# A change to a kernel

A Trainium2 kernel in raw Bass. Each change is traced through the code before it is run; then its result is given, and at the end why.

## The inputs

From the reference program:

~~~python
kernel_name = 'mk_seq_postln_d2_jaxref_r8_9a7290'
~~~

The reference program's inputs, by name, type and shape:

~~~text
L0_attn_hidden_states: float32 [8, 512, 128]
L0_attn_Wq: float32 [128, 1024]
L0_attn_Wk: float32 [128, 1024]
L0_attn_Wv: float32 [128, 1024]
L0_attn_Wo: float32 [1024, 128]
L0_attn_rel_bias_table: float32 [32, 16]
L0_ffn_gate_W: float32 [128, 8]
L0_ffn_gate_b: float32 [8]
L0_ffn_W1: float32 [8, 128, 256]
L0_ffn_b1: float32 [8, 256]
L0_ffn_W2: float32 [8, 256, 128]
L0_ffn_b2: float32 [8, 128]
L0_ffn_ln_gamma: float32 [128]
L0_ffn_ln_beta: float32 [128]
L1_attn_qkv_w: float32 [128, 384]
L1_attn_qkv_b: float32 [384]
L1_attn_qn_scale: float32 [8]
L1_attn_qn_bias: float32 [8]
L1_attn_kn_scale: float32 [8]
L1_attn_kn_bias: float32 [8]
L1_attn_ttt_gate: float32 [128, 512]
L1_attn_ttt_val: float32 [128, 512]
L1_attn_ttt_proj: float32 [512, 128]
L1_attn_proj_w: float32 [128, 128]
L1_attn_proj_b: float32 [128]
L1_ffn_norm_weight: float32 [128]
L1_ffn_router_weight: float32 [16, 128]
L1_ffn_router_bias: float32 [16]
L1_ffn_fc1_weight: float32 [16, 512, 128]
L1_ffn_fc1_bias: float32 [16, 512]
L1_ffn_fc2_weight: float32 [16, 128, 512]
L1_ffn_fc2_bias: float32 [16, 128]
~~~

## The kernel

This version passes the check below. Parts that the changes do not touch are left out, as marked.

~~~python
from contextlib import ExitStack
import math
import numpy as np
import concourse.bass as bass
from concourse import mybir
from concourse.alu_op_type import AluOpType as ALU
F32 = mybir.dt.float32
F32R = mybir.dt.float32r
BF16 = mybir.dt.bfloat16
I32 = mybir.dt.int32
U32 = mybir.dt.uint32
ACT = mybir.ActivationFunctionType
AX = mybir.AxisListType
P = 128
D = 128
BATCH, SEQ = 8, 512
N_TOK = BATCH * SEQ
TILES = N_TOK // P
CHUNKS = N_TOK // 512
HEADS, D_KV = 16, 64
# ... lines 21 to 32 left out
class Core:
# ... lines 34 to 37 left out
    def sem(self, name):
        self.n += 1
        self.semaphores.append(self.nc.alloc_semaphore(f"{name}_{self.n}"))
        return self.semaphores[-1]
# ... lines 42 to 45 left out
    def sb(self, stack, name, shape, dt=F32):
        self.n += 1
        return stack.enter_context(self.nc.sbuf_tensor(f"{name}_{self.n}", shape, dt))
# ... lines 49 to 51 left out
def prepare(core, ins, keep):
    nc = core.nc
    x, ident, wo, bias = (keep[k] for k in ("x", "ident", "wo", "bias"))
# ... lines 55 to 58 left out
    keep["x_in"], keep["bias_in"], keep["wo_in"] = x_in, bias_in, wo_in = tuple(core.sem(n) for n in names)
    with ExitStack() as st:
        whole = [core.sb(st, n, [P, HEADS * D_KV]) for n in ("wq", "wk", "wv")]
        onehot = core.sb(st, "onehot", [BUCKETS, 2 * SEQ])
        table = core.sb(st, "table", [BUCKETS, HEADS])
        line = core.sb(st, "line", [HEADS, 2 * SEQ])
        line_ps = [core.ps(st, f"line_ps{i}", [HEADS, SEQ]) for i in range(2)]
        names = ("b_in", "zeroed", "line_done", "line_copied", "line_out", "w_hi_ready")
        b_in, zeroed, line_done, line_copied, line_out, w_hi_ready = (core.sem(n) for n in names)
        w_in = [core.sem(f"w_in{i}") for i in range(3)]
        block = st.enter_context(nc.Block())
        @block.sync
        def _(sp):
            sp.dma_start(onehot[:, :], ins["relpos_onehot"]).then_inc(b_in, 16)
            sp.dma_start(table[:, :], ins["L0_attn_rel_bias_table"]).then_inc(b_in, 16)
            for i, name in enumerate(("Wq", "Wk", "Wv")):
# ... lines 75 to 79 left out
            for h in range(HEADS):
                src = bass.AP(bias_line.tensor, h * 2 * SEQ, [[1, P], [1, BIAS_W]])
                sp.dma_start(bias[:, h, :], src).then_inc(bias_in, 16)
            for half in range(2):
                sp.dma_start(wo[half * D_KV:(half + 1) * D_KV, :, :], ins["L0_attn_Wo"].rearrange("(h p) d -> p h d", p=D_KV)).then_inc(wo_in, 16)
# ... lines 85 to 110 left out
def transpose_tokens(core, src, dst, ident):
    nc = core.nc
    with ExitStack() as st:
        bank = [core.ps(st, f"tt{i}", [P, 4, P]) for i in range(4)]
        turn_done, by_act, by_dve = core.sem("tt_done"), core.sem("tt_by_act"), core.sem("tt_by_dve")
        block = st.enter_context(nc.Block())
        @block.tensor
        def _(pe):
            for c in range(CHUNKS):
# ... lines 120 to 123 left out
                mm.then_inc(turn_done, 1)
        @block.scalar
        def _(act):
            for c in range(0, CHUNKS, 2):
                act.wait_ge(turn_done, c + 1)
                act.copy(dst[:, c * 512:(c + 1) * 512], bank[c % 4][:, :, :].rearrange("p a b -> p (a b)")).then_inc(by_act, 1)
        @block.vector
        def _(dve):
            for c in range(1, CHUNKS, 2):
                dve.wait_ge(turn_done, c + 1)
                dve.tensor_copy(dst[:, c * 512:(c + 1) * 512], bank[c % 4][:, :, :].rearrange("p a b -> p (a b)")).then_inc(by_dve, 1)
def transpose_parts(core, src, parts, ident):
    nc = core.nc
    hi, lo = parts
    with ExitStack() as st:
        bank = [core.ps(st, f"tp{i}", [P, 4, P]) for i in range(4)]
        turn_done, hi_ready, lo_ready = core.sem("tp_done"), core.sem("tp_hi"), core.sem("tp_lo")
        block = st.enter_context(nc.Block())
        @block.tensor
        def _(pe):
            for c in range(CHUNKS):
# ... lines 145 to 148 left out
                mm.then_inc(turn_done, 1)
        @block.scalar
        def _(act):
            for c in range(CHUNKS):
                act.wait_ge(turn_done, c + 1)
                act.copy(hi[:, c * 512:(c + 1) * 512], flat(bank[c % 4][:, :, :])).then_inc(hi_ready, 1)
        @block.vector
        def _(dve):
            for c in range(CHUNKS):
                dve.wait_ge(hi_ready, c + 1)
                dve.tensor_tensor(lo[:, c * 512:(c + 1) * 512], flat(bank[c % 4][:, :, :]), hi[:, c * 512:(c + 1) * 512].bitcast(F32),
                                  ALU.subtract).then_inc(lo_ready, 1)
PASSES = ((0, 0), (0, 1), (1, 0))
def attention(core, keep):
    nc = core.nc
    x, ident, wo, bias = (keep[k] for k in ("x", "ident", "wo", "bias"))
    wq, wk, wv = keep["wq_parts"], keep["wk_parts"], keep["wv_parts"]
    x_in, bias_in, wo_in = keep["x_in"], keep["bias_in"], keep["wo_in"]
    QT = SEQ // P
    PAIRS = HEADS // 2
    STEPS = PAIRS * BATCH
    GROUP = 4
    GW = GROUP * D_KV
    with ExitStack() as st:
        two = lambda name, shape, dt=F32: [core.sb(st, f"{name}{i}", shape, dt) for i in range(2)]
        rows = core.sb(st, "rows", [P, QT, D])
        xT = two("xT", [P, SEQ], F32R)
        q, k = ([two(f"{n}_{i}", [P, SEQ], F32R) for i in range(2)] for n in "qk")
        prob = [two(f"prob_{i}", [P, QT, SEQ]) for i in range(2)]
# ... lines 178 to 193 stand in the diff
                step(r, 0, r, False)
            with eng.Fori(1, BATCH - 1) as b:
                for r in range(PAIRS):
                    step(PAIRS * b + r, b, r, False)
            for r in range(PAIRS):
                step(STEPS - PAIRS + r, BATCH - 1, r, True)
            for r in range(2):
                step(STEPS + r, BATCH, r, True)
        is_step = lambda s: not isinstance(s, int) or 0 <= s < STEPS
        after = lambda s, n: not isinstance(s, int) or s >= n
# ... lines 204 to 234 stand in the diff
                pe.wait_ge(staged, b + 1)
                for j in range(QT):
                    mm = pe.transpose(misc_ps[0][:, tile_of(j)], rows[:, j, :], ident[:, :])
                mm.then_inc(x_turned, 1)
            def project(to, w, r):
                for n, (u, v) in enumerate(PASSES):
                    mm = pe.matmul(to[:, :], wide(w[u], r), xT[v][:, :], start=(n == 0), stop=(n == 2))
                mm.then_inc(qk_done, 1)
            def make_values(b, n, m):
                group, first = n // 2, n % 2 * 2
                for t in range(2):
                    for i, (u, v) in enumerate(PASSES):
                        mm = pe.matmul(misc_ps[m][:, t * GW:(t + 1) * GW], xT[u][:, tile_of(first + t)], wv[v][:, group * GW:(group + 1) * GW],
                                       start=(i == 0), stop=(i == 2))
                mm.then_inc(val_done, 1)
            def scores(s, p, i):
                if i == 0:
                    pe.wait_ge(qk_lo, 2 * s + 2)
                if after(s, 1) or i >= 1:
                    pe.wait_ge(scored, 8 * s + 2 * i)
                for n, (u, v) in enumerate(PASSES):
                    for a in range(2):
                        mm = pe.matmul(score_ps[a][:, :], q[p][u][head(a), tile_of(i)], k[p][v][head(a), :], start=(n == 0), stop=(n == 2))
                mm.then_inc(score_done, 1)
# ... lines 259 to 265 stand in the diff
                    mm = pe.transpose(turn_ps[g % 2][:, tile_of(t)], prob[p][a][:, t, tile_of(c)], ident[:, :])
                mm.then_inc(turn_done, 1)
            def context(back, r, a):
                if after(back, 1) or a:
                    pe.wait_ge(ctx_ready, 2 * back + a)
                if a == 0 and r % 2 == 0:
                    pe.wait_ge(val_lo, (back - r) + r + 2)
                for c in range(QT):
                    pe.wait_ge(turned_lo, 8 * back + QT * a + c + 1)
                    for n in range(2):
                        mm = pe.matmul(ctx_ps[:, :], val[r // 2 % 2][:, c, r % 2 * 2 + a, :], probT[n][:, c, :],
                                       start=(c == 0 and n == 0), stop=(c == QT - 1 and n == 1))
# ... lines 278 to 288 stand in the diff
                now, turns, sums = is_step(s), after(s, 1) and is_step(back), after(s, 2) and is_step(earlier)
                br = (r - 1) % PAIRS
                if now:
                    scores(s, p, 0)
                if turns:
                    turn(back, 1 - p, 0)
                    turn(back, 1 - p, 1)
                if now:
                    for n, m in value_pairs(r):
                        make_values(b, n, m)
                    if r == PAIRS - 1 and not last:
                        turn_rows(b + 1)
                if sums:
                    add_head(earlier, b if r >= 2 else b - 1, (r - 2) % PAIRS, 1)
                if now:
                    scores(s, p, 1)
                if turns:
                    turn(back, 1 - p, 2)
                    turn(back, 1 - p, 3)
                if now and not (last and r == PAIRS - 1):
                    if r == PAIRS - 1:
                        pe.wait_ge(x_lo, b + 2)
                    elif r == PAIRS - 2:
                        pe.wait_ge(val_lo, PAIRS * b + PAIRS)
                    else:
                        pe.wait_ge(val_lo, PAIRS * b + r + 1)
                    project(misc_ps[1], wq, (r + 1) % PAIRS)
                    project(misc_ps[0], wk, (r + 1) % PAIRS)
                if now:
                    scores(s, p, 2)
                if turns:
# ... lines 320 to 322 left out
                if now:
                    scores(s, p, 3)
                if turns:
                    turn(back, 1 - p, 6)
                    turn(back, 1 - p, 7)
                    if isinstance(s, int) and s == 1:
# ... lines 329 to 332 left out
            pe.wait_ge(x_lo, 1)
# ... lines 334 to 337 left out
        def _(act):
            def copy_rows(b):
                act.wait_ge(x_turned, b + 1)
                act.copy(xT[0][:, :], misc_ps[0][:, :]).then_inc(x_hi, 1)
            def copy_qk(s, p, j):
                act.wait_ge(qk_done, 2 * s + j + 1)
                if j == 0 and after(s, 2):
                    act.wait_ge(score_done, QT * (s - 1))
                act.copy((q, k)[j][p][0][:, :], misc_ps[1 - j][:, :]).then_inc(qk_hi, 1)
            def copy_values(b, n, m):
                group = 4 * b + n // 2
                act.wait_ge(val_done, PAIRS * b + n + 1)
                if after(group, 2):
                    act.wait_ge(ctx_done, 4 * (group - 1))
                first = n % 2 * 2
                act.copy(val[n // 2 % 2][:, first:first + 2, :, 0:D_KV], misc_ps[m][:, :].rearrange("p (t h d) -> p t h d", t=2, h=GROUP)).then_inc(val_hi, 1)
            def turn(back, g):
                act.wait_ge(turn_done, 8 * back + g + 1)
                if g % QT == 0 and (g or after(back, 1)):
                    act.wait_ge(ctx_done, 2 * back + g // QT)
                act.copy(probT[0][:, g % QT, :], turn_ps[g % 2][:, :]).then_inc(turned_hi, 1)
            def copy_context(back, a):
                act.wait_ge(ctx_done, 2 * back + a + 1)
                if after(back, 1):
                    act.wait_ge(sum_done, 2 * back + a - 1)
                act.copy(ctxT[a][:, :], ctx_ps[:, :]).then_inc(ctx_ready, 1)
            def exps(s, p, i, a):
                act.wait_ge(scored, 8 * s + 2 * i + a + 1)
                act.activation(prob[p][a][:, i, :], prob[p][a][:, i, :], ACT.Exp, bias=negmax[p][:, i, a:a + 1], scale=-1.0,
                               accum_out=total[p][:, i, a:a + 1]).then_inc(exp_done, 1)
            def step(s, b, r, last):
                p, back, earlier = r % 2, s - 1, s - 2
                now, turns, sums = is_step(s), after(s, 1) and is_step(back), after(s, 2) and is_step(earlier)
# ... lines 371 to 377 stand in the diff
                            turn(back, 2 * i + a)
                        if now:
                            exps(s, p, i, a)
                    if now and i == 0:
                        for n, m in value_pairs(r):
                            copy_values(b, n, m)
                        if r == PAIRS - 1 and not last:
                            copy_rows(b + 1)
                    if now and i == 1 and not (last and r == PAIRS - 1):
                        copy_qk(s + 1, 1 - p, 0)
                        copy_qk(s + 1, 1 - p, 1)
                if now:
                    exps(s, p, 2, 0)
                    exps(s, p, 2, 1)
                if turns:
                    copy_context(back, 0)
                    turn(back, 4)
                    turn(back, 5)
                for a in range(2):
                    if turns:
                        turn(back, 6 + a)
                    if now:
# ... lines 400 to 405 left out
        def _(dve):
            def rest_of_rows(b):
                dve.wait_ge(x_hi, b + 1)
                dve.tensor_tensor(xT[1][:, :], misc_ps[0][:, :], xT[0][:, :].bitcast(F32), ALU.subtract).then_inc(x_lo, 1)
            def rest_of_qk(s, p, j):
                dve.wait_ge(qk_hi, 2 * s + j + 1)
                t = (q, k)[j][p]
                dve.tensor_tensor(t[1][:, :], misc_ps[1 - j][:, :], t[0][:, :].bitcast(F32), ALU.subtract).then_inc(qk_lo, 1)
            def rest_of_values(b, n, m):
                dve.wait_ge(val_hi, PAIRS * b + n + 1)
                first = n % 2 * 2
                t = val[n // 2 % 2][:, first:first + 2, :, :]
                dve.tensor_tensor(t[:, :, :, D_KV:], misc_ps[m][:, :].rearrange("p (t h d) -> p t h d", t=2, h=GROUP), t[:, :, :, 0:D_KV].bitcast(F32),
                                  ALU.subtract).then_inc(val_lo, 1)
            def score(s, p, i, a, h):
                if a == 0:
                    dve.wait_ge(score_done, QT * s + i + 1)
                    dve.memset(carrier[0:1, i:i + 1], 0.0)
                first = i * P
                dve.tensor_tensor_reduce(prob[p][a][:, i, :], score_ps[a][:, :], bias[:, h, first:first + SEQ][:, ::-1], -1.0, 3.0e38,
                                         ALU.add, ALU.min, negmax[p][:, i, a:a + 1]).then_inc(scored, 1)
# ... lines 427 to 442 stand in the diff
                        score(s, p, i, 1, 2 * r + 1)
                    if turns:
                        rest_of_turn(back, 2 * i)
                        rest_of_turn(back, 2 * i + 1)
                    if i == 0:
                        if now:
                            for n, m in value_pairs(r):
# ... lines 450 to 468 stand in the diff
                if now:
                    score(s, p, 3, 0, 2 * r)
                    score(s, p, 3, 1, 2 * r + 1)
# ... lines 472 to 485 stand in the diff
    ORDER = (0, 1, 3, 2)
    with ExitStack() as st:
        sq = [core.sb(st, f"ln_sq{i}", [P, G, D]) for i in range(2)]
        tot, var = core.sb(st, "ln_tot", [P, TILES]), core.sb(st, "ln_var", [P, TILES])
        std, inv = core.sb(st, "ln_std", [P, TILES]), core.sb(st, "ln_inv", [P, TILES])
        summed, meaned, centred, last_centred, squared, var_ready, var_eps, std_ready, inv_ready, scaled = (core.sem("ln_" + n) for n in (
            "summed", "meaned", "centred", "last_centred", "squared", "var_ready", "var_eps", "std_ready", "inv_ready", "scaled"))
        block = st.enter_context(nc.Block())
        tiles = [slice(g * G, (g + 1) * G) for g in range(GROUPS)]
        wide = lambda v, g: v[:, tiles[g]].unsqueeze(2).to_broadcast([P, G, D])
        @block.vector
        def _(dve):
            for g in range(GROUPS):
                dve.tensor_reduce(tot[:, tiles[g]], src[:, tiles[g], :], AX.X, ALU.add).then_inc(summed, 1)
                dve.wait_ge(summed, g + 1)
                dve.tensor_scalar(tot[:, tiles[g]], tot[:, tiles[g]], 1.0 / D, None, ALU.mult).then_inc(meaned, 1)
            dve.wait_ge(meaned, GROUPS)
            dve.tensor_tensor(dst[:, tiles[3], :], src[:, tiles[3], :], wide(tot, 3), ALU.subtract).then_inc(last_centred, 1)
            for k, g in enumerate(ORDER):
                dve.wait_ge(squared, k + 1)
                dve.tensor_reduce(var[:, tiles[g]], sq[k % 2][:, :, :], AX.X, ALU.add).then_inc(var_ready, 1)
# ... lines 507 to 509 left out
            dve.reciprocal(inv[:, :], std[:, :]).then_inc(inv_ready, 1)
            dve.wait_ge(inv_ready, 1)
            dve.wait_ge(centred, 2)
            for g in (0, 1):
                dve.tensor_tensor(dst[:, tiles[g], :], dst[:, tiles[g], :], wide(inv, g), ALU.mult).then_inc(scaled, 1)
        @block.scalar
        def _(act):
            for k, g in enumerate(ORDER):
# ... lines 518 to 526 left out
            act.wait_ge(inv_ready, 1)
            for t in range(3 * G, 4 * G):
                act.activation(dst[:, t, :], dst[:, t, :], ACT.Copy, scale=inv[:, t:t + 1])
        @block.gpsimd
        def _(pool):
# ... lines 532 to 535 left out
            pool.wait_ge(inv_ready, 1)
            pool.tensor_tensor(dst[:, tiles[2], :], dst[:, tiles[2], :], wide(inv, 2), ALU.mult).then_inc(scaled, 1)
def steps(eng, step, total, lag, peel, period=2):
    for n in range(peel):
        step(n, n % period)
    with eng.Fori(peel // period, total // period) as i:
        for p in range(period):
            step(period * i + p, p)
    for n in range(total, total + lag):
# ... lines 545 to 548 left out
def gates_0(core, ins, keep):
    nc = core.nc
    xT, hot, top = keep["xT"], keep["hot"], keep["top"]
    with ExitStack() as st:
# ... lines 553 to 557 left out
        logits_done, did, exp_done, rank_ready = (core.sem(n) for n in ("logits_done", "did", "exp_done", "rank_ready"))
        block = st.enter_context(nc.Block())
        over = lambda v: v.unsqueeze(2).to_broadcast([P, TILES, E_0])
        along = lambda v: v[:, :].unsqueeze(1).to_broadcast([P, TILES, E_0])
# ... lines 562 to 572 left out
        def _(act):
            act.wait_ge(did, 3)
            act.activation(w[:, :, :], w[:, :, :], ACT.Exp).then_inc(exp_done, 1)
        @block.vector
        def _(dve):
# ... lines 578 to 587 left out
            dve.wait_ge(exp_done, 1)
            then(dve.tensor_reduce(m[:, :], w[:, :, :], AX.X, ALU.add))
            then(dve.reciprocal(r[:, :], m[:, :]))
# ... lines 591 to 603 left out
def places_0(core, keep):
    nc = core.nc
    hot, top, source, weight, expert, home = (keep[k] for k in ("hot", "top", "source", "weight", "expert", "home"))
    R, S, K = 2, SLOT_TILES, SLOT_GROUPS
    with ExitStack() as st:
        ones, before = core.sb(st, "ones", [P, P]), core.sb(st, "before", [P, P])
        token, lane, tile_no = core.sb(st, "token", [P, TILES]), core.sb(st, "lane", [P, P]), core.sb(st, "tile_no", [P, S])
        carry_t, carry_e = core.sb(st, "carry_t", [P, R * E_0, TILES]), core.sb(st, "carry_e", [P, R, E_0])
        total, run, slot = (core.sb(st, n, [P, R * E_0, TILES]) for n in ("total", "run", "slot"))
# ... lines 613 to 621 left out
        ones_ready, const_ready, counted, did, tiled, weighed, turned_back = (core.sem(n) for n in (
# ... lines 623 to 626 left out
        def _(pool):
# ... lines 628 to 639 left out
            for i in range(R):
                pool.wait_ge(tiled, i + 1)
                pool.tensor_tensor(what[i][:, :, 1, :], in_tile[i][:, :, :], top[:, i, :].unsqueeze(2).to_broadcast([P, TILES, S]),
# ... lines 643 to 659 left out
        def _(dve):
# ... lines 661 to 670 left out
            then(dve.tensor_copy(apart(total), by_expert(total_ps)))
            dve.wait_ge(const_ready, CONSTS)
            then(dve.tensor_tensor_scan(flat(run[:, :, :]), flat(carry_t[:, :, :]), flat(total[:, :, :]), 0.0, ALU.mult, ALU.add))
# ... lines 674 to 690 left out
            for i in range(R):
                then(dve.tensor_tensor(in_tile[i][:, :, :], high[:, i, :].unsqueeze(2).to_broadcast([P, TILES, S]),
                                       tile_no[:, :].unsqueeze(1).to_broadcast([P, TILES, S]), ALU.is_equal))
                dve.tensor_tensor(in_lane[i][:, :, :], low[:, i, :].unsqueeze(2).to_broadcast([P, TILES, P]),
                                  lane[:, :].unsqueeze(1).to_broadcast([P, TILES, P]), ALU.is_equal).then_inc(tiled, 1)
# ... lines 696 to 709 left out
def experts_0(core, keep, i):
# ... lines 711 to 714 left out
    IN_W, OUT_W = table.shape[1], result.shape[1]
    G, F, RING = PAIR, H_0 // P, 4
    GROUPS = SLOT_GROUPS
    with ExitStack() as st:
# ... lines 719 to 722 left out
        one, spare = core.sb(st, "one", [P, 1]), core.sb(st, "spare", [P, RING])
# ... lines 724 to 726 left out
        (one_ready, ids_ready, x_turned, x_ready, rest_ready, h_done, hs_ready, h_turned, hT_ready, y_done, y_ready, row_ready) = (core.sem(n) for n in names)
        gathered, sent = [core.sem(f"gathered{j}") for j in range(RING)], [core.sem(f"sent{j}") for j in range(RING)]
# ... lines 729 to 744 left out
        def _(pool):
            pool.memset(one[:, :], 1.0).then_inc(one_ready, 1)
            pool.wait_ge(one_ready, 1)
            if i == 0:
                pool.wait_ge(keep["x_out"], 16)
            def step(n, p):
                if not live(n):
                    return
                if again(n, RING):
                    pool.wait_ge(x_turned, n - RING + 1)
                    pool.wait_ge(rest_ready, n - RING + 1)
                pool.tensor_copy(ids[p][:, :], source[:, i, bass.ds(G * n, G)]).then_inc(ids_ready, 1)
                pool.wait_ge(ids_ready, n + 1)
                pool.tensor_tensor(spare[:, p:p + 1], one[:, :], one[:, :], ALU.mult)
                for g in range(G):
                    pool.indirect_dma_start(out=xg[p][:, g, :], out_offset=None, in_=table,
                                            in_offset=bass.IndirectOffsetOnAxis(ap=ids[p][:, g:g + 1], axis=0)).then_inc(gathered[p], 16)
            run(pool, step)
        @block.tensor
        def _(pe):
            if i == 0:
                pe.wait_ge(keep["w_in"], 96)
            def step(n, p):
                if live(n):
# ... lines 769 to 773 left out
                    mm.then_inc(x_turned, 1)
# ... lines 775 to 806 left out
        def _(act):
            def step(n, p):
                if live(n):
                    act.wait_ge(x_turned, n + 1)
# ... lines 811 to 824 left out
        def _(dve):
            if i == 0:
                dve.wait_ge(keep["w_in"], 96)
            def step(n, p):
                m, q = n - 1, (p - 1) % 2
                if live(m):
# ... lines 831 to 834 left out
                    dve.tensor_tensor(hs[q][:, :, :], h_ps[q][:, :].rearrange("p (g h) -> p g h", g=G),
                                      b1[:, bass.ds(e, 1), :].to_broadcast([P, G, H_0]), ALU.add).then_inc(hs_ready, 1)
                m, q, r = n - 3, (p - 1) % 2, (p - 3) % RING
                if live(m):
# ... lines 839 to 842 left out
                    dve.tensor_tensor(y[q][:, :, :], y_ps[q][:, 0:G * D].rearrange("p (g d) -> p g d", g=G),
                                      b2[:, bass.ds(e, 1), :].to_broadcast([P, G, D]), ALU.add).then_inc(y_ready, 1)
# ... lines 845 to 850 left out
                    for g in range(G):
                        last = dve.scalar_tensor_tensor(row[r][:, g, OUT_W - D:], y[q][:, g, :], weight[:, i, bass.ds(G * m + g, 1)],
                                                        rest[r][:, g, :], ALU.mult, ALU.add)
                    last.then_inc(row_ready, 1)
            run(dve, step)
        @block.sync
        def _(sp):
            def step(n, p):
                m, r = n - 3, (p - 3) % RING
                if live(m):
                    sp.wait_ge(row_ready, m + 1)
                    sp.dma_start(result.rearrange("(j p) w -> p j w", p=P)[:, bass.ds(G * m, G), :], row[r][:, :, :]).then_inc(sent[r], 16)
# ... lines 863 to 865 left out
def finish_0(core, keep, gamma, beta):
    nc = core.nc
    x = keep["x"]
    GROUPS, G = 4, TILES // 4
    with ExitStack() as st:
# ... lines 871 to 873 left out
        mean, var, std, inv = ([core.sb(st, f"{n}{i}", [P, TILES]) for i in range(2)] for n in ("fmean", "fvar", "fstd", "finv"))
        did, finished = core.sem("fdid"), core.sem("finished")
        fetched = [core.sem(f"fetched{g}") for g in range(GROUPS)]
        centred, squared, var_ready, rooted, inv_ready = ([core.sem(f"{n}{i}") for i in range(2)] for n in (
# ... lines 878 to 883 left out
        def _(pool):
            for t in range(TILES):
                pool.indirect_dma_start(out=f[:, t, :], out_offset=None, in_=keep["last_rows"],
                                        in_offset=bass.IndirectOffsetOnAxis(ap=keep["home"][:, t:t + 1], axis=0)).then_inc(fetched[t // G], 16)
        @block.vector
        def _(dve):
# ... lines 890 to 903 left out
            def invert(k, g):
                dve.wait_ge(rooted[k], g + 1)
                dve.reciprocal(inv[k][:, tiles[g]], std[k][:, tiles[g]]).then_inc(inv_ready[k], 1)
            then(dve.tensor_tensor(plus[:, :, :], x[:, :, :], along(beta, TILES), ALU.add))
            for g in range(GROUPS + 1):
# ... lines 909 to 917 left out
                if g < GROUPS:
                    invert(0, g)
                    dve.wait_ge(inv_ready[0], g + 1)
# ... lines 921 to 925 left out
        def _(act):
# ... lines 927 to 934 left out
            for g in range(GROUPS + 1):
# ... lines 936 to 941 left out
                if g >= 1:
                    act.wait_ge(inv_ready[1], g)
                    for t in range((g - 1) * G, g * G):
                        act.activation(x[:, t, :], f[:, t, :], ACT.Copy, scale=inv[1][:, t:t + 1]).then_inc(finished, 1)
# ... lines 946 to 948 left out
def ffn_0(core, ins, keep):
# ... lines 950 to 954 left out
    with ExitStack() as st:
# ... lines 956 to 962 left out
        keep["w_in"], keep["x_out"] = w_in, x_out = core.sem("w_in"), core.sem("x_out")
        keep["gw"], keep["gb"], keep["g_in"] = gw, gb, g_in = core.sb(st, "gw", [P, E_0]), core.sb(st, "gb", [P, E_0]), core.sem("g_in")
# ... lines 965 to 986 left out
TTT_HEADS, HD = 16, 8
# ... lines 988 to 991 left out
def qkv(core, ins, keep):
    nc = core.nc
    xT, qk, v = keep["xT"], keep["qk"], keep["v"]
    GROUPS, G = 8, TILES // 8
    with ExitStack() as st:
# ... lines 997 to 1000 left out
        inv = core.sb(st, "inv", [P, TILES, 2 * TTT_HEADS])
        qk_ps = [core.ps(st, f"qk_ps{i}", [P, SEQ]) for i in range(6)]
        v_ps = [core.ps(st, f"v_ps{i}", [P, SEQ]) for i in range(2)]
        laid, mm_done, biased, squared, summed, rooted, did_a, did_b = (core.sem(n) for n in (
            "laid", "mm_done", "biased", "squared", "summed", "rooted", "did_a", "did_b"))
        eps_done, inv_ready, v_biased = (core.sem(n) for n in ("eps_done", "inv_ready", "v_biased"))
        v_done, v_copied = core.sem("v_done"), core.sem("v_copied")
        block = st.enter_context(nc.Block())
        group = lambda g: slice(g * G, (g + 1) * G)
        def finish(eng, g, did):
            heads = qk[:, group(g), :].rearrange("p t (h d) -> p (t h) d", d=HD)
            wide = lambda v: v[:, group(g), :].rearrange("p t h -> p (t h)").unsqueeze(2).to_broadcast([P, G * 2 * TTT_HEADS, HD])
            eng.wait_ge(inv_ready, g + 1)
            eng.tensor_tensor(heads, heads, wide(inv), ALU.mult).then_inc(did, 1)
            for k, (other, op) in enumerate(((scale, ALU.mult), (shift, ALU.add))):
                eng.wait_ge(did, 3 * (g // 2) + k + 1)
                eng.tensor_tensor(qk[:, group(g), :], qk[:, group(g), :], other[:, :].unsqueeze(1).to_broadcast([P, G, 2 * D]), op).then_inc(did, 1)
# ... lines 1018 to 1030 left out
        def _(dve):
            dve.wait_ge(p_in, 96)
            for g in range(GROUPS + 2):
# ... lines 1034 to 1038 left out
                if k >= 0:
# ... lines 1040 to 1042 left out
                    dve.reciprocal(inv[:, group(k), :], norm[:, group(k), :]).then_inc(inv_ready, 1)
# ... lines 1044 to 1067 left out
        def _(pool):
            pool.wait_ge(p_in, 96)
            for i, wide in enumerate((scale, shift, scale, shift)):
                half = wide[:, (i // 2) * D:(i // 2 + 1) * D].rearrange("p (h d) -> p h d", d=HD)
                pool.tensor_copy(half, small[:, i, :].unsqueeze(1).to_broadcast([P, TTT_HEADS, HD])).then_inc(laid, 1)
            pool.wait_ge(laid, 4)
            for g in range(GROUPS):
                pool.wait_ge(v_copied, g + 1)
                pool.tensor_tensor(v[:, group(g), :], v[:, group(g), :],
                                   b[:, 2 * D:].unsqueeze(1).to_broadcast([P, G, D]), ALU.add).then_inc(v_biased, 1)
# ... lines 1078 to 1081 left out
def ttt_grads(core, keep, grad_ps):
# ... lines 1083 to 1086 left out
    RING = 4
    with ExitStack() as st:
        sb = lambda name, shape: [core.sb(st, f"{name}{i}", shape) for i in range(2)]
        parts = lambda name, shape: [core.sb(st, f"{name}_{half}", shape, F32R) for half in ("hi", "lo")]
# ... lines 1091 to 1100 left out
        (kT_staged, k_staged, u_done, v_done, sg_ready, v_copied, s_ready, h_ready, c_ready, slope_ready, w_ready,
         h_turned, hT_ready, pred_done, dp_ready, dp_turned, dpT_ready, dh_done, du_ready, dv_ready,
         dwp_done, dwg_done, dwv_done, dpT_hi, w_hi, w_lo) = (core.sem(n) for n in names)
# ... lines 1104 to 1108 left out
        def _(pool):
            def step(n, r):
                p = r % 2
                if live(n):
                    if again(n):
                        pool.wait_ge(v_done, n - 1)
                    for k in range(2):
                        pool.tensor_copy(kTs[p][k][:, :], kT[k][:, bass.ds(n * P, P)]).then_inc(kT_staged, 1)
                l = n - 2
                if live(l):
                    if again(l):
                        pool.wait_ge(dwv_done, l - 1)
                    pool.tensor_copy(ks[p][:, :], qk[:, bass.ds(l, 1), D:2 * D].rearrange("p a d -> p (a d)")).then_inc(k_staged, 1)
# ... lines 1122 to 1130 left out
        def _(pe):
# ... lines 1132 to 1136 left out
            def step(n, r):
# ... lines 1138 to 1172 left out
                if live(o):
                    pe.wait_ge(k_staged, o + 1)
                    pe.wait_ge(du_ready, o + 1)
                    pe.matmul(dwg_ps[:, :], ks[q][:, :], du[q][:, :], start=isinstance(o, int) and o == 0,
                              stop=isinstance(o, int) and o == TILES - 1, skip_group_check=True).then_inc(dwg_done, 1)
                    pe.wait_ge(dv_ready, o + 1)
                    pe.matmul(dwv_ps[:, :], ks[q][:, :], dv[q][:, :], start=isinstance(o, int) and o == 0,
                              stop=isinstance(o, int) and o == TILES - 1, skip_group_check=True).then_inc(dwv_done, 1)
            run(pe, step)
        @block.scalar
        def _(act):
            for whole, (hi, _) in trained:
                act.copy(hi[:, :], whole[:, :]).then_inc(w_hi, 1)
# ... lines 1186 to 1209 left out
        def _(dve):
            for k, (whole, (hi, lo)) in enumerate(trained):
                dve.wait_ge(w_hi, k + 1)
                dve.tensor_tensor(lo[:, :], whole[:, :], hi[:, :].bitcast(F32), ALU.subtract).then_inc(w_lo, 1)
# ... lines 1214 to 1247 left out
def newton_schulz(core, keep, grad_ps):
# ... lines 1249 to 1252 left out
    M = 3
    with ExitStack() as st:
# ... lines 1255 to 1257 left out
        part, norm, inv = core.sb(st, "part", [P, M]), core.sb(st, "norm", [P, M]), core.sb(st, "inv", [P, M])
# ... lines 1259 to 1262 left out
        copied, squared, totals, rooted, inv_ready, scaled, turned, x_ready, xT_ready = (core.sem(n) for n in (
            "copied", "squared", "totals", "rooted", "inv_ready", "scaled", "turned", "x_ready", "xT_ready"))
        a_done, a_copied, b_half, aa_done, b_ready, bx_done, bxT_done, updated, const_ready, eps_done = (core.sem(n) for n in (
# ... lines 1266 to 1290 left out
        def _(dve):
# ... lines 1292 to 1295 left out
            dve.reciprocal(inv[:, :], norm[:, :]).then_inc(inv_ready, 1)
            dve.wait_ge(inv_ready, 1)
            dve.wait_ge(squared, M)
            for m in range(M):
                dve.tensor_scalar(first[m], first[m], inv[:, m:m + 1], None, ALU.mult).then_inc(scaled, 1)
# ... lines 1301 to 1324 left out
        def _(pe):
            pe.wait_ge(squared, M)
            pe.matmul(xT_ps[0][:, 0, 0:M], ones[:, :], part[:, :], start=True, stop=True).then_inc(totals, 1)
            for m in range(M):
                pe.wait_ge(scaled, m + 1)
# ... lines 1330 to 1353 left out
def ttt_output(core, ins, keep):
    nc = core.nc
    x, qT, wpT = (keep[k] for k in ("x", "q_parts", "projT"))
    with ExitStack() as st:
        pw, pb = core.sb(st, "proj_w", [P, D]), core.sb(st, "proj_b", [P, D])
        wpp = core.sb(st, "wpp", [P, HC, D])
        wg, wv = ([core.sb(st, f"o{n}_{half}", [P, HID], F32R) for half in ("hi", "lo")] for n in ("wg", "wv"))
        w_hi, w_lo = core.sem("ow_hi"), core.sem("ow_lo")
# ... lines 1362 to 1367 left out
        p_in, fused, fuse_copied, biased, u_done, sg_ready, s_ready, h_ready, o_done, added = (core.sem(n) for n in (
# ... lines 1369 to 1375 left out
        def _(pool):
            pool.wait_ge(p_in, 32)
            pool.tensor_tensor(x[:, :, :], x[:, :, :], pb[:, :].unsqueeze(1).to_broadcast([P, TILES, D]), ALU.add).then_inc(biased, 1)
        @block.tensor
        def _(pe):
# ... lines 1381 to 1395 left out
            def output(k, p):
                pe.wait_ge(h_ready, HC * (k + 1))
                if not isinstance(k, int) or k >= 2:
                    pe.wait_ge(added, k - 1)
# ... lines 1400 to 1490 left out
        turned = [core.sb(st, f"turned_{half}", [P, N_TOK], F32R) for half in ("hi", "lo")]
# ... lines 1492 to 1506 left out
RING = 4
ROW_W = D + E_1
ACC_W = D + 4
def route_1(core, ins, keep):
    nc = core.nc
    x, xT, rows, by_expert, ident = (keep[k] for k in ("x", "xT", "rows", "by_expert", "ident"))
    with ExitStack() as st:
        sq = [core.sb(st, f"rsq{i}", [P, TILES // 4, D]) for i in range(2)]
        ms, inv = core.sb(st, "ms", [P, TILES]), core.sb(st, "rinv", [P, TILES])
# ... lines 1516 to 1518 left out
        with ExitStack() as ph:
            block = ph.enter_context(nc.Block())
            G = TILES // 4
# ... lines 1522 to 1568 left out
        w_in, turned, copied, logits_done, wide_done, wide_ready, spread, did2, exp_done = (core.sem(n) for n in (
# ... lines 1570 to 1618 left out
def choose_1(core, keep):
# ... lines 1620 to 1622 left out
    with ExitStack() as st:
        i32 = lambda name, shape: core.sb(st, name, shape, I32)
        diff, same, before = i32("diff", [P, P]), core.sb(st, "same", [P, P]), core.sb(st, "before", [P, P])
# ... lines 1626 to 1631 left out
        FIRST, START, STEPS = 3, 8, 6
# ... lines 1633 to 1679 left out
        hi, lo = core.sb(st, "hi", [P, SEQ]), core.sb(st, "lo", [P, SEQ])
# ... lines 1681 to 1736 left out
        G = 8
# ... lines 1738 to 1809 left out
def experts_1(core, ins, keep):
# ... lines 1811 to 1813 left out
    with ExitStack() as st:
        sb = lambda name, shape, dt=F32: [core.sb(st, f"{name}{i}", shape, dt) for i in range(2)]
# ... lines 1816 to 1818 left out
        one_col, spare = core.sb(st, "one_col", [P, 1]), core.sb(st, "spare", [P, RING, 2])
# ... lines 1820 to 1990 left out
def combine_1(core, keep):
    nc = core.nc
    x, acc_dram = keep["x"], keep["acc_dram"]
    with ExitStack() as st:
        acc = core.sb(st, "acc", [P, TILES, ACC_W])
        idle, inv = core.sb(st, "idle", [P, TILES]), core.sb(st, "cinv", [P, TILES])
# ... lines 1997 to 2041 left out
    core = Core(nc)
# ... lines 2043 to 2049 left out
            part = lambda name, shape: [core.sb(attn, f"{name}_{half}", shape, F32R) for half in ("hi", "lo")]
            for name in ("wq", "wk", "wv"):
                keep[name + "_parts"] = part(name, [P, HEADS * D_KV])
            keep["wo"] = core.sb(attn, "wo", [P, HEADS, D])
# ... lines 2054 to 2079 left out
~~~

## The check

Each version is built for the chip and then run in the instruction-level simulator with its race detector on. The run must end, and the outputs must be finite and agree with the reference within bounds. A version can fail by a data race, a semaphore race, a deadlock, NaN or inf, wrong values, a read of memory that it has not written, or a refusal by the build. The simulator fills memory that was never written with NaN and refuses most reads of bytes that still belong to an earlier tile.

## Change 1, to the kernel above

~~~diff
--- before.py
+++ after.py
@@ -178,16 +178,18 @@
         probT = two("probT", [P, QT, SEQ], F32R)
         val = two("val", [P, QT, GROUP, 2 * D_KV], F32R)
         ctxT = two("ctxT", [P, SEQ])
-        negmax, total, inv = two("negmax", [P, QT, 2]), two("total", [P, QT, 2]), two("inv", [P, QT, 2])
-        carrier, one, spare = core.sb(st, "carrier", [P, 2 * QT]), core.sb(st, "one", [1, 1]), core.sb(st, "spare", [1, 3 * PAIRS])
+        negmax, total = two("negmax", [P, QT, 2]), two("total", [P, QT, 2])
+        inv = [core.sb(st, f"inv{i}", [P, QT, 2]) for i in range(4)]
+        scaled = two("scaled", [P, QT, D])
+        carrier, one, spare = core.sb(st, "carrier", [P, 2 * QT]), core.sb(st, "one", [1, 1]), core.sb(st, "spare", [1, 2 * PAIRS])
         bank = lambda name: core.ps(st, name, [P, SEQ])
         score_ps, turn_ps = [bank("score_ps0"), bank("score_ps1")], [bank("turn_ps0"), bank("turn_ps1")]
         misc_ps = [bank("misc_ps0"), bank("misc_ps1")]
         ctx_ps, out_ps = bank("ctx_ps"), bank("out_ps")
-        names = ("score_done", "scored", "exp_done", "inv_ready", "prob_ready", "turn_done", "turned_hi", "turned_lo", "ctx_done", "ctx_ready",
-                 "val_done", "val_hi", "val_lo", "qk_done", "qk_hi", "qk_lo", "staged", "x_turned", "x_hi", "x_lo", "sum_done", "added", "one_ready")
-        (score_done, scored, exp_done, inv_ready, prob_ready, turn_done, turned_hi, turned_lo, ctx_done, ctx_ready,
-         val_done, val_hi, val_lo, qk_done, qk_hi, qk_lo, staged, x_turned, x_hi, x_lo, sum_done, added, one_ready) = (core.sem(n) for n in names)
+        names = ("score_done", "scored", "exp_done", "inv_ready", "turn_done", "turned_hi", "turned_lo", "ctx_done", "ctx_ready",
+                 "val_done", "val_hi", "val_lo", "qk_done", "qk_hi", "qk_lo", "staged", "x_turned", "x_hi", "x_lo", "sum_done", "scaled_ready", "added", "one_ready")
+        (score_done, scored, exp_done, inv_ready, turn_done, turned_hi, turned_lo, ctx_done, ctx_ready,
+         val_done, val_hi, val_lo, qk_done, qk_hi, qk_lo, staged, x_turned, x_hi, x_lo, sum_done, scaled_ready, added, one_ready) = (core.sem(n) for n in names)
         block = st.enter_context(nc.Block())
         def steps_of(eng, step):
             for r in range(PAIRS):
@@ -204,31 +206,34 @@
         head = lambda a: slice(a * D_KV, (a + 1) * D_KV)
         tile_of = lambda i: slice(i * P, (i + 1) * P)
         wide = lambda w, r: w[:, r * P:(r + 1) * P]
-        CUTS = ((0, 2), (2, 3), (3, 4))
         def value_pairs(r):
             return ((r, 0),) if r < 6 else ((6, 0), (7, 1)) if r == 6 else ()
         @block.gpsimd
         def _(pool):
             def stage(b):
                 pool.tensor_copy(rows[:, :, :], x[:, bass.ds(b * QT, QT), :] if not isinstance(b, int) else x[:, b * QT:(b + 1) * QT, :]).then_inc(staged, 1)
+            def add(back, b, r, a):
+                pool.wait_ge(scaled_ready, 2 * back + a + 1)
+                if after(back, 1) or a:
+                    pool.wait_ge(added, 2 * back + a)
+                pool.tensor_tensor(spare[:, 2 * r + a:2 * r + a + 1], one[:, :], one[:, :], ALU.mult)
+                mine = x[:, b * QT:(b + 1) * QT, :] if isinstance(b, int) else x[:, bass.ds(b * QT, QT), :]
+                pool.tensor_tensor(mine, mine, scaled[a][:, :, :], ALU.add).then_inc(added, 1)
             def step(s, b, r, last):
-                if not is_step(s):
-                    return
-                p = r % 2
-                if r == 3 and not last:
+                back, earlier = s - 1, s - 2
+                if after(s, 2) and is_step(earlier):
+                    add(earlier, b if r >= 2 else b - 1, (r - 2) % PAIRS, 1)
+                if after(s, 1) and is_step(back):
+                    add(back, b if r >= 1 else b - 1, (r - 1) % PAIRS, 0)
+                if r == 3 and not last and is_step(s):
                     pool.wait_ge(x_turned, b + 1)
                     stage(b + 1)
-                for n, (lo, hi) in enumerate(CUTS):
-                    pool.wait_ge(inv_ready, 3 * s + n + 1)
-                    pool.tensor_tensor(spare[:, 3 * r + n:3 * r + n + 1], one[:, :], one[:, :], ALU.mult)
-                    for i in range(lo, hi):
-                        for a in range(2):
-                            pool.tensor_scalar(prob[p][a][:, i, :], prob[p][a][:, i, :], inv[p][:, i, a:a + 1], None, ALU.mult).then_inc(prob_ready, 1)
             pool.memset(one[:, :], 1.0).then_inc(one_ready, 1)
             pool.wait_ge(x_in, 16)
             stage(0)
             pool.wait_ge(one_ready, 1)
             steps_of(pool, step)
+            pool.wait_ge(added, HEADS * BATCH)
         @block.tensor
         def _(pe):
             def turn_rows(b):
@@ -259,7 +264,7 @@
             def turn(back, p, g):
                 a, c = g // QT, g % QT
                 if c == 0:
-                    pe.wait_ge(prob_ready, 8 * back + 7 + a)
+                    pe.wait_ge(exp_done, 8 * back + 7 + a)
                 if after(back, 1) or g >= 2:
                     pe.wait_ge(turned_lo, 8 * back + g - 1)
                 for t in range(QT):
@@ -278,11 +283,10 @@
                 mm.then_inc(ctx_done, 1)
             def add_head(back, b, r, a):
                 pe.wait_ge(ctx_ready, 2 * back + a + 1)
-                if r == 0 and a == 0 and after(b, 1):
-                    pe.wait_ge(added, b)
+                if after(back, 1) or a:
+                    pe.wait_ge(scaled_ready, 2 * back + a)
                 for t in range(QT):
-                    mm = pe.matmul(out_ps[:, tile_of(t)], ctxT[a][:, tile_of(t)], wo[:, 2 * r + a, :],
-                                   start=(r == 0 and a == 0 and t == 0), stop=(r == PAIRS - 1 and a == 1), skip_group_check=True)
+                    mm = pe.matmul(out_ps[:, tile_of(t)], ctxT[a][:, tile_of(t)], wo[:, 2 * r + a, :], start=True, stop=True)
                 mm.then_inc(sum_done, 1)
             def step(s, b, r, last):
                 p, back, earlier = r % 2, s - 1, s - 2
@@ -371,7 +375,7 @@
                 if sums:
                     copy_context(earlier, 1)
                 if now and after(s, 2):
-                    act.wait_ge(inv_ready, 3 * (s - 1))
+                    act.wait_ge(inv_ready, s - 1)
                 for i in range(2):
                     for a in range(2):
                         if turns:
@@ -427,16 +431,21 @@
             def rest_of_turn(back, g):
                 dve.wait_ge(turned_hi, 8 * back + g + 1)
                 dve.tensor_tensor(probT[1][:, g % QT, :], turn_ps[g % 2][:, :], probT[0][:, g % QT, :].bitcast(F32), ALU.subtract).then_inc(turned_lo, 1)
-            def invert(s, p, n):
-                lo, hi = CUTS[n]
-                dve.wait_ge(exp_done, 8 * s + 2 * hi)
-                dve.reciprocal(inv[p][:, lo:hi, :], total[p][:, lo:hi, :]).then_inc(inv_ready, 1)
+            def invert(back, r):
+                dve.wait_ge(exp_done, 8 * back + 8)
+                dve.reciprocal(inv[r % 4][:, :, :], total[r % 2][:, :, :]).then_inc(inv_ready, 1)
+            def scale_head(back, r, a):
+                dve.wait_ge(sum_done, 2 * back + a + 1)
+                dve.wait_ge(inv_ready, back + 1)
+                if after(back, 1):
+                    dve.wait_ge(added, 2 * back + a - 1)
+                dve.tensor_tensor(scaled[a][:, :, :], out_ps[:, :].rearrange("p (t d) -> p t d", t=QT),
+                                  inv[r % 4][:, :, a:a + 1].to_broadcast([P, QT, D]), ALU.mult).then_inc(scaled_ready, 1)
             def step(s, b, r, last):
-                p, back = r % 2, s - 1
-                now, turns = is_step(s), after(s, 1) and is_step(back)
+                p, back, earlier = r % 2, s - 1, s - 2
+                now, turns, sums = is_step(s), after(s, 1) and is_step(back), after(s, 2) and is_step(earlier)
                 if now and after(s, 2):
                     dve.wait_ge(turn_done, 8 * (s - 1))
-                    dve.wait_ge(prob_ready, 8 * (s - 1))
                 for i in range(2):
                     if now:
                         score(s, p, i, 0, 2 * r)
@@ -450,19 +459,17 @@
                                 rest_of_values(b, n, m)
                             if r == PAIRS - 1 and not last:
                                 rest_of_rows(b + 1)
-                        if r == 1 and after(b, 1):
-                            dve.wait_ge(sum_done, HEADS * b)
-                            mine = x[:, (b - 1) * QT:b * QT, :] if isinstance(b, int) else x[:, bass.ds((b - 1) * QT, QT), :]
-                            dve.tensor_tensor(mine, mine, out_ps[:, :].rearrange("p (t d) -> p t d", t=QT), ALU.add).then_inc(added, 1)
+                        if turns:
+                            invert(back, (r - 1) % PAIRS)
+                        if sums:
+                            scale_head(earlier, (r - 2) % PAIRS, 1)
                 if now:
-                    invert(s, p, 0)
                     if not (last and r == PAIRS - 1):
                         rest_of_qk(s + 1, 1 - p, 0)
                     score(s, p, 2, 0, 2 * r)
                     score(s, p, 2, 1, 2 * r + 1)
                     if not (last and r == PAIRS - 1):
                         rest_of_qk(s + 1, 1 - p, 1)
-                    invert(s, p, 1)
                 if turns:
                     rest_of_turn(back, 4)
                     rest_of_turn(back, 5)
@@ -472,14 +479,12 @@
                 if turns:
                     rest_of_turn(back, 6)
                     rest_of_turn(back, 7)
-                if now:
-                    invert(s, p, 2)
+                    scale_head(back, (r - 1) % PAIRS, 0)
             rest_of_rows(0)
             rest_of_qk(0, 0, 0)
             rest_of_qk(0, 0, 1)
             dve.wait_ge(bias_in, 16 * HEADS)
             steps_of(dve, step)
-            dve.wait_ge(added, BATCH)
 def layernorm(core, src, dst):
     nc = core.nc
     GROUPS, G = 4, TILES // 4
~~~

### Trace

1. The diff, in order.
   - Allocation: `inv` becomes four `[P, QT, 2]` buffers, `scaled` (two `[P, QT, D]`) is new, and `spare` shrinks from 24 to 16 columns. Semaphore `prob_ready` goes and `scaled_ready` comes.
   - Pool: `CUTS` and the in-place scaling of `prob` go. `add(back, b, r, a)` adds `scaled[a]` into `x`, and a final wait on `added` is new.
   - PE: `turn` waits on `exp_done`. `add_head` waits on `scaled_ready` and uses `start=True, stop=True` on each quarter of `out_ps`.
   - ACT: the `inv_ready` wait becomes `s - 1`.
   - DVE: `invert` runs once per step for `back`, `scale_head` is new, the `prob_ready` wait and the once-per-batch `x` addition go, and so does the last `added` wait.

2. Names and space. The names and the unpacked tuple both run score_done, scored, exp_done, inv_ready, turn_done and on to sum_done, scaled_ready, added, one_ready, in equal order. `spare` is indexed `2 * r + a` with r at most 7, so the last column is 15 of 16. `scaled` adds 2*4*128*4 = 4096 bytes per partition and `inv` adds 64. The printed attention buffers come near 198 KiB, but other allocations are left out, so the full total cannot be formed. The PSUM list is unchanged at eight banks.

3. Does the algebra hold? `exps` gives exp(v - max) unnormalised, with `total` per query. `turn`, `context` and the product with `wo` are linear in a query row. `out_ps[:, tile_of(t)]` takes `ctxT[a][:, tile_of(t)]` as stationary operand, so its partition is the query within tile t. `inv[..][:, t, a]` has the same partition and tile. Multiplying after `wo` is therefore the same factor, but each head now needs its own product. `start=True` on every head supplies that, and `x` does the summing. Since exp(0)=1 occurs in each row, `total` is about 1 or more and the reciprocal is finite.

4. Do four starts in one bank spoil the earlier quarters? The Trainium skill's PSUM page says `first_mm` clears only the written bits over the bank, not data. Each quarter is one complete matmul with nothing to accumulate later, so t=0's data survive t=1 to 3.

5. `turn` reads `prob` after `pe.wait_ge(exp_done, 8 * back + 7 + a)`. ACT issues exps (0,0),(0,1),(1,0),(1,1),(2,0),(2,1),(3,0),(3,1). Head 0's last tile is the seventh and head 1's the eighth. ACT is a strict FIFO and each increment is attached to its activation. For back=0 the waits are 7 and 8; for back=63 they are 511 and 512. Both match.

6. What did the removed DVE wait on `prob_ready` protect? At s=2, `score` rewrites `prob[0]` and `negmax[0]`. The remaining `dve.wait_ge(turn_done, 8 * (s - 1))` asks for 8, all turns of step 0. The fifth of these followed `exp_done >= 8`, so ACT has finished with both buffers, and PE has read `prob`. At s=40 the value is 312, the turns through step 38. Covered.

7. `total`: at ACT step s the wait is `inv_ready >= s - 1`. For s=2 that is 1, and `invert(0)` has read `total[0]`. For s=40 it is 39, which includes `invert(38)` on `total[0]`. `invert(back, r)` itself waits `exp_done >= 8*back+8`. It runs at DVE step s-1 for s-2, before anything needing ACT step s, so that direction makes no cycle.

8. `inv` ring: pair modulo 4 equals back modulo 4, as PAIRS is 8. `invert(4)` at DVE step 5 rewrites `inv[0]`. Its last reader is `scale_head(0, .., 1)` at step 2. `scale_head(2, .., 1)` at step 4 waits `added >= 4`, so adds 0 to 3 are complete, and these follow scales 0 to 3. The old reads are finished. The reciprocal-to-reader dependence on one engine is covered by `dve.wait_ge(inv_ready, back + 1)`; the Trainium skill's VectorE page says DRAIN does not make that read safe.

9. Number heads k = 2*back + a. DVE step s scales k=2s-3, then at its end 2s-2. Pool step s adds 2s-3 then 2s-2. PE has `add_head(earlier, ..., 1)` as 2s-3. The call for `(back, 0)` falls in lines left out, so its exact place cannot be quoted; the unchanged counters `sum_done` and `ctx_ready` need it before the next step's odd head.
   - `add_head` waits `scaled_ready >= k`, so head k-1 has been read out of `out_ps`: no bank overlap with DVE.
   - `scale_head` waits `sum_done >= k+1` and `added >= k-1`. `scaled[a]` was last used by k-2, whose add is number k-1. For k=0 and 1 the buffers are fresh.
   - Pool waits `scaled_ready >= k+1` and `added >= k`, so each read-modify-write of `x` follows the preceding one.

10. Does the new DVE blocking close a loop? At step s, `scale_head(earlier, 1)` precedes `score(s, p, 1, ...)`. PE issues `add_head(earlier, 1)` before `scores(s, p, 1)`, after turns 0 and 1, values and possibly `turn_rows`. Turn 1 needs `turned_lo >= 8*back`, finished one step earlier. The add needs `ctx_ready`, copied at the start of ACT step s, and `scaled_ready >= 2s-3`, finished at the end of DVE step s-1. None waits on a later DVE instruction.

11. At the end of DVE step s, `scale_head(back, .., 0)` waits for the sum of head 2s-2. That needs `ctx_ready >= 2s-1`, from ACT's `copy_context(back, 0)`. Its `ctx_done` needs `turned_lo` up to 8*back+4, supplied in the i loop. If context for a=1 comes first on PE, its `turned_lo >= 8*back+8` is supplied by `rest_of_turn(back, 7)`, printed just before the scale. `scores(s, p, 3)` needs scores already produced. No cycle in the printed lines.

12. Pool staging: at r=3, `stage(b + 1)` follows adds 2s-3 and 2s-2, so it may be later than before. PE first needs it at r=7, in `turn_rows(b + 1)`. The adds it follows depend only on step r=3. `x_turned >= b+1` was met at r=7 of the previous batch. `stage` reads rows of batch b+1, which no add has yet touched.

13. Batch indices for `x`. s=1: back=0, batch 0. s=8b, r=0: both heads go to b-1. s=8b+1: the odd head goes to b-1, the even head of 8b to b. s=8b+2: both to b. s=64: b-1=7 for k=125 and 126. s=65: only `sums` holds, k=127 in batch 7. DVE reaches that scale inside `i == 0`, as `if sums` does not depend on `now`. The count ends at 128, and `pool.wait_ge(added, HEADS * BATCH)` asks for 128.

14. Operands: `scale_head` has one PSUM input, one SBUF broadcast, and 4-byte SBUF output on DVE. `add` has only SBUF operands on Pool, and each Q7 core works on its own partitions. The dummy product writes `spare[:, ...]` from `one`, guarded by `one_ready`; successive rewrites of a column are separated by `added` waits.

15. `copy_context` keeps `sum_done >= 2*back + a - 1`. `sum_done` still advances once per head, so `ctxT[a]` is released as before.

16. Weighing: no fault was met. The riskiest new access is PE overwriting `out_ps` while DVE still scales the last head, closed by `pe.wait_ge(scaled_ready, 2 * back + a)`. Remaining doubt lies in the unprinted `add_head` call and the space total. The forecast is a pass.

Verdict before the run: it passes the check (chance of passing: 87 in 100).

### Result

The version passed the check.

## Why change 1 passed

A near version failed with a data race:

~~~text
RaceCondition: Single-core race (core 0)
READ(x_1) without proper synchronization with prior op WRITE(x_1) which is Pool instruction #12, but this READ is only synchronized with Pool instructions through #9.
Prior Instruction I-135 :  PL TensorTensor out=[dt.float32@x_1_set:[[4096, 128], [1, 512]]] in=[dt.float32@x_1_set:[[4096, 128], [1, 512]], dt.float32@scaled0_60_set:[[512, 128], [1, 512]]] op=AluOpType.add  update:S[added_94]++1
Current Instruction I-138 :  PL TensorTensor out=[dt.float32@x_1_set:[[4096, 128], [1, 512]]] in=[dt.float32@x_1_set:[[4096, 128], [1, 512]], dt.float32@scaled1_61_set:[[512, 128], [1, 512]]] op=AluOpType.add  update:S[added_94]++1
~~~

From that version to this one:

~~~diff
--- before.py
+++ after.py
@@ -215,4 +215,6 @@
             def add(back, b, r, a):
                 pool.wait_ge(scaled_ready, 2 * back + a + 1)
+                if after(back, 1) or a:
+                    pool.wait_ge(added, 2 * back + a)
                 pool.tensor_tensor(spare[:, 2 * r + a:2 * r + a + 1], one[:, :], one[:, :], ALU.mult)
                 mine = x[:, b * QT:(b + 1) * QT, :] if isinstance(b, int) else x[:, bass.ds(b * QT, QT), :]
~~~

The easiest break is the running sum that this change moves into `x` on Pool. `add` does `pool.tensor_tensor(mine, mine, scaled[a][:, :, :], ALU.add)` once per head, so consecutive adds within a batch read and write the same rows of `x`. The wait on `scaled_ready` shows that DVE has produced the new addend. It says nothing about the previous Pool add.

The line that keeps it right is `pool.wait_ge(added, 2 * back + a)`. For head k = 2*back + a it waits until adds 0 to k-1 are complete, and `if after(back, 1) or a:` skips it only for k = 0.

The near version lacks exactly those two lines. Its message names I-135, which adds `scaled0` into `x_1`, and I-138, which adds `scaled1` into the same `x_1` and reads it synchronised only through Pool #9 while the writer is #12. The two are likely heads 0 and 1.

The message supplies the rule: program order on Pool does not order a read after an earlier Pool write. The GPSIMD page likewise says consecutive Pool instructions are no barrier when a different core wrote the partitions. Here both operands appear to start at partition 0, so each core reads only partitions that it wrote itself, and the case that page describes does not arise. What is shown is the race detector's rule. No chip run is shown.

The trace in hindsight. The forecast was right. Step 9 decided it with "`added >= k`, so each read-modify-write of `x` follows the preceding one"; the near version's race confirms that this wait is needed. Step 16 instead named the `out_ps` overwrite as riskiest; its guard `pe.wait_ge(scaled_ready, 2 * back + a)` was not removed in any run shown.

The recounted values hold: 511 and 512, 312, `added >= 4` for `scale_head(2, .., 1)`, and 128 adds.

Step 2's "near 198 KiB" rested on `BIAS_W`, whose value is left out. Steps 9 to 11 rested partly on the unprinted even-head `add_head` call. The pass settles both doubts for the build and the simulator, not for a chip.

To carry over. When a change turns a sum into repeated in-place Pool adds on one buffer, check that a wait or an explicit drain puts each add behind the completion of the add before it; the semaphore of its new addend does not show that if, as here, the addend's producer has not waited for that add.
